# A change to a kernel

A Trainium2 kernel in raw Bass. Each change is traced through the code before it is run; then its result is given, and at the end why.

## The inputs

The reference program's inputs, by name, type and shape:

~~~text
L0_attn_x: float32 [4, 1024, 512]
L0_attn_Wqkv: float32 [512, 1536]
L0_attn_bqkv: float32 [1536]
L0_attn_Wo: float32 [512, 512]
L0_attn_bo: float32 [512]
L0_ffn_router_weight: float32 [16, 512]
L0_ffn_e_bias: float32 [16]
L0_ffn_w_up: float32 [16, 512, 256]
L0_ffn_w_down: float32 [16, 256, 512]
L0_ffn_shared_up: float32 [512, 1024]
L0_ffn_shared_down: float32 [1024, 512]
L0_c: float32 [4, 512]
L0_wmod: float32 [512, 3072]
~~~

## The kernel

This version passes the check below. Parts that the changes do not touch are left out, as marked.

~~~python
import concourse.bass as bass
from concourse import mybir
from contextlib import ExitStack
P = 128
D = 512
KC = D // P
H, DH = 16, 32
NB, S = 4, 1024
T = NB * S
NT = S // P
SCALE = float(DH) ** -0.5
MASKED = -10000.0 / SCALE
NEG = -1e30
EPS = 1e-5
PRIMED = 1
SA, CA1, GA, SB, CB1, GB, GABO = range(7)
def setup_phase(nc, K):
    f32 = mybir.dt.float32
    ALU, ACT = mybir.AluOpType, mybir.ActivationFunctionType
    ctx = ExitStack()
    with ctx:
        sb = lambda n, s, d=f32: ctx.enter_context(nc.sbuf_tensor(n, s, d))
# ... lines 23 to 36 left out
        pm = [ctx.enter_context(nc.psum_tensor(f"pmod{i}", [P, 512], f32)) for i in range(7)]
# ... lines 38 to 42 left out
        block = ctx.enter_context(nc.Block())
        @block.sync
        def _(sp):
# ... lines 46 to 51 left out
            sp.dma_start(bo4[:, :], K.bo.rearrange("(a n) -> a n", a=1).broadcast_to([NB, D])).then_inc(w_in, 16)
# ... lines 53 to 59 left out
        def _(pool):
# ... lines 61 to 67 left out
            nc.gpsimd.affine_select(out=K.ident[:, :], in_=K.ident[:, :], compare_op=ALU.not_equal, fill=1.0, base=0,
                                    pattern=[[-1, P]], channel_multiplier=1).then_inc(consts, 1)
            nc.gpsimd.affine_select(out=K.mask[:, 512 - P:512], in_=K.mask[:, 512 - P:512], compare_op=ALU.is_ge, fill=NEG, base=0,
# ... lines 71 to 83 left out
        def _(dve):
# ... lines 85 to 90 left out
            nc.vector.tensor_tensor(silu[:, :, :], cT[:, :, :], sig[:, :, :], ALU.mult).then_inc(silu_done, 1)
# ... lines 92 to 97 left out
            for i, src in ((0, 2), (1, 5)):
                dve.wait_ge(mag_done, i + 1)
                nc.vector.tensor_scalar(sgn[:, i, :], pm[src][0:NB, :], 0.0, 0.5, ALU.is_ge, ALU.subtract).then_inc(step, 1)
            dve.wait_ge(step, 6)
            for i, kind in ((0, GA), (1, GB)):
                nc.vector.scalar_tensor_tensor(modr[:, kind, :], mag[:, i, :], 0.5, sgn[:, i, :], ALU.max, ALU.mult)\
# ... lines 104 to 108 left out
            nc.vector.tensor_tensor(modr[:, GABO, :], modr[:, GA, :], bo4[:, :], ALU.mult).then_inc(step, 1)
            for k in range(KC):
                dve.wait_ge(hi_done, k + 1)
                nc.vector.tensor_tensor(K.wlo[:, k, :], wraw[:, k, :], K.whi[:, k, :].bitcast(f32), ALU.subtract)
# ... lines 113 to 133 left out
def attention_phase(nc, K):
    f32, f32r = mybir.dt.float32, mybir.dt.float32r
    ALU, ACT, AX = mybir.AluOpType, mybir.ActivationFunctionType, mybir.AxisListType
    NPAIR = H // 2
# ... lines 138 to 171 left out
    TOTAL = {k: ring.count(k) for k in set(ring)}
    assert len(ring) % 3 == 0, len(ring)
    ctx = ExitStack()
    with ctx:
        sb = lambda n, s, d=f32: ctx.enter_context(nc.sbuf_tensor(n, s, d))
        sem = lambda n: ctx.enter_context(nc.semaphore(n))
# ... lines 178 to 182 left out
        with nc.sbuf_tensor("xt", [P, NT, D], f32) as xt:
# ... lines 184 to 198 left out
        pb = lambda n, s: ctx.enter_context(nc.psum_tensor(n, s, f32))
# ... lines 200 to 231 left out
        block = ctx.enter_context(nc.Block())
        @block.sync
        def _(sp):
            with sp.Fori(0, NB) as b:
                for p in range(NPAIR):
                    if p >= NSLOT:
                        sp.wait_ge(sc_done, b * (NPAIR * NST) + NST * (p - NSLOT + 1))
                        apart(sp)
# ... lines 240 to 249 left out
                sp.dma_start(ga_bc[:, :], K.modd[bass.ds(b, 1), GA, :].broadcast_to([P, D])).then_inc(mod2_in, 16)
                sp.dma_start(gabo_bc[:, :], K.modd[bass.ds(b, 1), GABO, :].broadcast_to([P, D])).then_inc(mod2_in, 16)
                for j in range(NT):
                    if j >= 2:
                        sp.wait_ge(x1_ready, b * NT + j - 1 + PRIMED)
                    sp.dma_start(xr[:, j % 2, :], K.x[bass.ds(b * S + OUT[j] * P, P), :]).then_inc(xr_in[j % 2], 16)
                    if j >= 1:
                        sp.wait_ge(x1_ready, b * NT + j + PRIMED)
                        sp.dma_start(K.x1d[bass.ds(b * S + OUT[j - 1] * P, P), :], u[:, (j - 1) % 2, :]).then_inc(x1_out[(j - 1) % 2], 16)
                sp.wait_ge(x1_ready, b * NT + NT + PRIMED)
                sp.dma_start(K.x1d[bass.ds(b * S + OUT[NT - 1] * P, P), :], u[:, (NT - 1) % 2, :]).then_inc(x1_out[(NT - 1) % 2], 16)
# ... lines 261 to 263 left out
        def _(pool):
            def ln_rstd(f, j):
                pool.wait_ge(mv_ready, f * NT + j + 1)
                apart(pool)
# ... lines 268 to 270 left out
            def upper_off(b, p, s):
# ... lines 272 to 275 left out
                apart(pool)
                t = pr[:, g % PRB, :, off:off + P]
                nc.gpsimd.affine_select(out=t, in_=t, compare_op=ALU.is_ge, fill=0.0, base=0,
                                        pattern=[[0, 2], [1, P]], channel_multiplier=-1).then_inc(tri_done, 1)
            def normalise(b, n):
# ... lines 281 to 283 left out
                nc.gpsimd.tensor_tensor(t, t, oD[:, c, :], ALU.mult).then_inc(o_norm, 1)
# ... lines 285 to 310 left out
        def _(act):
# ... lines 312 to 328 left out
            def mt_evac(b, p):
                for z, c in enumerate(CHUNKS):
                    if z == 0 and p >= NSLOT:
                        act.wait_ge(sc_done, b * NPAIR * NST + NST * (p - NSLOT + 1))
                        apart(act)
# ... lines 334 to 356 left out
            def load_rows(f):
                with nc.allow_non_contiguous_dma(reason="512 numbers by partition"):
                    for i, kind in ((0, SA), (1, CA1)):
                        for k in range(KC):
                            act.dma_start(mod_t[:, i, k:k + 1], K.modd[bass.ds(f, 1), kind, k * P:(k + 1) * P].rearrange("a p -> p a"))\
                                .then_inc(mod_in, 16)
                for i in range(NT // 2):
                    act.dma_start(xt[:, 2 * i:2 * i + 2, :], K.x[bass.ds(f * S + i * 2 * P, 2 * P), :].rearrange("(j p) d -> p j d", p=P))\
# ... lines 365 to 404 left out
        def _(dve):
            def ln_stats(b, j):
# ... lines 407 to 412 left out
                apart(dve)
                nc.vector.bn_aggr(mv[:, j % 2, :], stats[:, j % 2, :]).then_inc(mv_ready, 1)
            def ln_norm(b, j):
                dve.wait_ge(rstd_ready, b * NT + j + 1)
                nc.vector.tensor_scalar(xt[:, j, :], xt[:, j, :], mv[:, j % 2, 0:1], rstd[:, j % 2, 1:2],
                                        ALU.subtract, ALU.mult).then_inc(xn_ready, 1)
            def split(f, j):
# ... lines 420 to 422 left out
                nc.vector.tensor_tensor(hlo[:, j, :, :], h[:, j % 2, :, :], hhi[:, :, j * P:(j + 1) * P].bitcast(f32),
                                        ALU.subtract).then_inc(hlo_ready, 1)
            def p_low(b, hg, some):
                for n in some:
# ... lines 427 to 429 left out
                    nc.vector.scalar_tensor_tensor(st[:, 2 * which + 1, c * CH:(c + 1) * CH], bank[:, :],
                                                   K.bias[:, which * KC + hg:which * KC + hg + 1],
                                                   st[:, 2 * which, c * CH:(c + 1) * CH].bitcast(f32),
                                                   ALU.add, ALU.subtract).then_inc(p_lo, 1)
            def m_reduce(b, p, n):
# ... lines 435 to 437 left out
                if k0 <= qt * P < k0 + w:
                    apart(dve)
# ... lines 440 to 444 left out
                else:
                    nc.vector.tensor_reduce(mx[:, heads[0]:heads[-1] + 1, qt, part],
                                            bank[:, 0:len(heads) * w].rearrange("p (e k) -> p e k", e=len(heads)),
                                            AX.X, ALU.max).then_inc(m_red, 1)
            def m_rows(b, p):
                base = b * NPAIR * 3 + p * 3
                dve.wait_ge(m_red, b * NPAIR * NM + (p + 1) * NM)
                nc.vector.tensor_tensor(mx[:, :, 4:NT, 0], mx[:, :, 4:NT, 0], mx[:, :, 4:NT, 1], ALU.max).then_inc(mstep, 1)
                dve.wait_ge(mstep, base + 1)
                nc.vector.tensor_scalar(negm[:, :, :], mx[:, :, :, 0].rearrange("p e t -> p t e"), MASKED, -1.0, ALU.max, ALU.mult)\
                    .then_inc(mstep, 1)
                dve.wait_ge(mstep, base + 2)
                nc.vector.tensor_copy(mhi[:, :, :], negm[:, :, :]).then_inc(mstep, 1)
                dve.wait_ge(mstep, base + 3)
                dve.wait_ge(mt_done, b * 16 + 2 * p + PRIMED)
                nc.vector.tensor_copy(S_t[:, :, 0::32], mhi[:, :, :].bitcast(f32))
                nc.vector.tensor_tensor(S_t[:, :, 1::32], negm[:, :, :], mhi[:, :, :].bitcast(f32), ALU.subtract).then_inc(s_ready, 1)
# ... lines 462 to 476 left out
            def batch(b, more):
# ... lines 478 to 499 left out
                for j in range(NT):
# ... lines 501 to 503 left out
                    nc.vector.tensor_tensor(u[:, j % 2, :], bank[:, :], ga_bc[:, :], ALU.mult).then_inc(u_ready, 1)
# ... lines 505 to 513 left out
        def _(pe):
            def bank_for(b, kind, n, more=True):
# ... lines 516 to 519 left out
                else:
# ... lines 521 to 524 left out
                    done = b * TOTAL[before] + positions[before].index(old) + 1
                    if before == "hT":
                        pe.wait_ge(h_ready, done + NT)
                    elif before == "w":
                        pe.wait_ge(u_ready, done + PRIMED)
                    else:
                        pe.wait_ge(freed[before], done)
# ... lines 532 to 565 left out
            def m_transpose(b, p):
                for z, c in enumerate(CHUNKS):
                    bank = bank_for(b, "mt", 2 * p + z)
                    pe.wait_ge(s_ready, b * NPAIR + p + 1)
                    apart(pe)
# ... lines 571 to 649 left out
def apart(eng):
    eng.nop(nofuse=True)
class Kept:
    pass
def program_a(nc, K, ctx):
    f32, f32r, bf16 = mybir.dt.float32, mybir.dt.float32r, mybir.dt.bfloat16
    sb = lambda n, s, d=f32: ctx.enter_context(nc.sbuf_tensor(n, s, d))
    K.ident = sb("ident", [P, P])
    K.expo = sb("expo", [P, 4])
    a = ExitStack()
    with a:
        sb = lambda n, s, d=f32: a.enter_context(nc.sbuf_tensor(n, s, d))
        K.whi = sb("whi", [P, KC, 3 * D], f32r)
        K.wlo = sb("wlo", [P, KC, 3 * D], f32r)
        K.wo = sb("wo_sb", [P, KC, D])
        K.bias = sb("bias", [P, 3 * KC])
        K.mask = sb("mask", [P, 512])
        K.V = sb("V", [P, NT * D + DH])
        K.S = sb("S", [P, NT, 64])
        K.stk = sb("stk", [P, NSLOT, 2, 2, S], f32r)
        with nc.sbuf_tensor("ones_row", [P, S // 4], f32) as K.ones_row:
            setup_phase(nc, K)
        attention_phase(nc, K)
E = 16
# ... lines 674 to 676 left out
EI = 256
EC = EI // P
CH = 512
TPC = CH // P
NCH = T // CH
T_FROM = FC - TPC
NTILE = T // P
REGION = T + P
NET = (2 * T + E * (P - 1)) // P
DUMMY = E * REGION
ROWS = DUMMY + P
AHEAD = 3
XR = 4
WR = 8
RAW = 3
WX = KC * EI
WN = WX + EC * D
SLOT = 2 * WX
assert WX == EC * D
def fetch_weights(nc, K, e):
    z = e % RAW
    nc.gpsimd.dma_start(K.raw[:, z, 0:WX].rearrange("p (k n) -> p k n", k=KC),
# ... lines 699 to 714 stand in the diff
    nc.gpsimd.tensor_tensor(dn[:, :, 1, :], K.raw[:, z, WX:WN].rearrange("p (k n) -> p k n", k=EC),
                            dn[:, :, 0, :].bitcast(mybir.dt.float32), mybir.AluOpType.subtract).then_inc(K.w_ready, 1)
def shared_phase(nc, K):
    f32, f32r, bf16, u32 = mybir.dt.float32, mybir.dt.float32r, mybir.dt.bfloat16, mybir.dt.uint32
    ALU, ACT, AX = mybir.AluOpType, mybir.ActivationFunctionType, mybir.AxisListType
    ctx = ExitStack()
    with ctx:
        sb = lambda n, s, d=f32: ctx.enter_context(nc.sbuf_tensor(n, s, d))
        pb = lambda n, s: ctx.enter_context(nc.psum_tensor(n, s, f32))
        sem = lambda n: ctx.enter_context(nc.semaphore(n))
        xb, h2 = [None, None], [None, None]
        for par in range(2):
            xb[par], h2[par] = sb(f"xb{par}", [P, TPC, D]), sb(f"h2_{par}", [P, TPC, D])
        ahi = sb("ahi", [P, FC, CH], f32r)
        alo = sb("alo", [P, FC, CH], f32r)
        dn_own = sb("dn_own", [P, FC - 2, D])
        turned = sb("turned", [P, 2, 2, KC, CH], f32r)
        thi, tlo = turned[:, :, 0, :, :], turned[:, :, 1, :, :]
        bc = sb("bc", [P, 2, 3, D])
        stats = sb("stats2", [P, TPC, 6])
        mv = sb("mv2", [P, TPC, 2])
# ... lines 736 to 757 left out
        upb = [pb(f"up{i}", [P, CH]) for i in range(2)]
        dnb = [pb(f"dn{i}", [P, D]) for i in range(2)]
        xb_in = [sem(f"xb_in{i}") for i in range(2)]
        bc_in = [sem(f"bc_in{i}") for i in range(2)]
        bn, mv_ready, var_eps, rstd_ready = sem("bn2"), sem("mv2_ready"), sem("var_eps2"), sem("rstd2_ready")
        h2_scaled, h2_ready = sem("h2_scaled"), sem("h2_ready")
        t_done, thi_ready, tlo_ready = sem("t2_done"), sem("thi_ready"), sem("tlo_ready")
        r_done, s_ready, step = sem("r_done"), sem("sig_ready"), sem("route_step")
        chosen_ready, place_done, slots_ready = sem("chosen_ready"), sem("place_done"), sem("slots_ready")
        sent = [sem(f"sent{i}") for i in range(2)]
        up_done, relu_ready, sq_ready, ahi_ready, alo_ready = (sem(n) for n in
            ("up_done", "relu_ready", "sq_ready", "ahi_ready", "alo_ready"))
        dn_done, y_scaled, y_ready = sem("dn_done"), sem("y_scaled"), sem("y_ready")
        y_out = [sem(f"y_out{i}") for i in range(2)]
        K.rwhi = sb("rwhi", [P, KC, E], f32r)
        K.rwlo = sb("rwlo", [P, KC, E], f32r)
        K.ebias = sb("ebias", [P, E])
        K.order = sb("order", [P, E])
        K.region = sb("region", [P, E])
        K.gtri = sb("gtri", [P, NG, NG])
        K.tri = sb("tri", [P, P], bf16)
        K.ones = sb("ones", [P, P], bf16)
        kf, jf, ef = sb("kf", [P, NTILE]), sb("jf", [P, 1]), sb("ef", [P, E])
        k_i, j_i, e_i = (sq[:, 0, at:at + n].bitcast(mybir.dt.int32) for at, n in ((0, NTILE), (NTILE, 1), (2 * NTILE, E)))
        scratch = bc[:, 0, :, :].rearrange("p a d -> p (a d)")
# ... lines 783 to 790 stand in the diff
                  (slice(2, 4), h2[1][:, :, :].rearrange("p j d -> p (j d)").rearrange("p (k n) -> p k n", k=2))]
        dn_raw = [(slice(0, FC - 2), dn_own[:, :, :]), (slice(FC - 2, FC), y[:, :, :])]
        raw_in, rw_in, hi_done, lo_done, rw_t, rw_split = (sem(n) for n in
            ("c_raw_in", "rw_in", "c_hi_done", "c_lo_done", "rw_t", "rw_split"))
        dn_in, dn_hi, dn_lo, rw_hi, zero_out, zeroed, consts = (sem(n) for n in ("dn_in", "dn_hi", "dn_lo", "rw_hi", "zero_out", "c_zeroed", "c_consts"))
        lg_copied, lt_done = sem("lg_copied"), sem("lt_done")
        iotas, table_step, pads_known, padded = sem("iotas"), sem("table_step"), sem("pads_known"), sem("padded")
        in_columns, in_rows = sem("in_columns"), sem("in_rows")
        block = ctx.enter_context(nc.Block())
        def rounds(first, loop, chunk):
            first()
            with loop as i:
                chunk(2 * i, 0, i)
                chunk(2 * i + 1, 1, i + 1)
            chunk(NCH - 2, 0, NB - 1)
            chunk(NCH - 1, 1, None)
        @block.sync
        def _(sp):
            def load_tile(r, par, j):
                sp.dma_start(xb[par][:, j, :], K.x1d[bass.ds(r * CH + j * P, P), :]).then_inc(xb_in[par], 16)
            def load_rows(b, par):
                sp.dma_start(bc[:, par, :, :], K.modd[bass.ds(b, 1), SB:GB + 1, :].broadcast_to([P, 3, D])).then_inc(bc_in[par], 16)
            def first():
                sp.dma_start(rw_raw, K.rw).then_inc(rw_in, 16)
                sp.dma_start(K.ebias[:, :], K.eb.rearrange("(a n) -> a n", a=1).broadcast_to([P, E])).then_inc(rw_in, 16)
# ... lines 816 to 828 left out
            def chunk(q, par, b):
                more = not isinstance(q, int)
                if not more and q == NCH - 1:
                    sp.wait_ge(pads_known, 1)
                    for e in range(E):
                        row = sp.value_load(K.padi[0:1, e:e + 1], min_val=e * REGION, max_val=e * REGION + T)
                        sp.dma_start(K.xs[bass.ds(row, P), :], zero[:, :]).then_inc(padded, 16)
                for j in range(TPC):
                    sp.wait_ge(y_ready, q * TPC + j + 1 + PRIMED)
                    sp.dma_start(K.part[bass.ds(q * CH + j * P, P), :], y[:, j % 2, :]).then_inc(y_out[j % 2], 16)
# ... lines 839 to 850 left out
        def _(pool):
            def inverse_deviation(r):
                pool.wait_ge(mv_ready, r * TPC + TPC)
                apart(pool)
                nc.gpsimd.tensor_scalar(rstd[:, 0, :], mv[:, :, 1], EPS, None, ALU.add).then_inc(var_eps, 1)
                pool.wait_ge(var_eps, r + 1)
                nc.gpsimd.tensor_tensor(rstd[:, 1, :], rstd[:, 0, :], K.expo[:, 0:TPC], ALU.pow).then_inc(rstd_ready, 1)
            def low(q, m):
                pool.wait_ge(ahi_ready, q * FC + m + 1)
                nc.gpsimd.tensor_tensor(alo[:, m, :], sq[:, m % 2, :], ahi[:, m, :].bitcast(f32), ALU.subtract).then_inc(alo_ready, 1)
            def send(par, n):
                c, j = n // TPC, n % TPC
                nc.gpsimd.indirect_dma_start(out=K.xs, out_offset=bass.IndirectOffsetOnAxis(ap=slotu[:, par, c, j:j + 1], axis=0),
                                             in_=h2[par][:, j, :], in_offset=None).then_inc(sent[par], 16)
            def chunk(q, par, b):
                n = 0
                for m in range(FC):
                    if b is None and 1 <= m <= RAW:
                        fetch_weights(nc, K, m - 1)
                    low(q, m)
                    if m == 1 and b is not None:
                        inverse_deviation(q + 1)
                    if m == 2:
                        pool.wait_ge(slots_ready, q + 1)
                        apart(pool)
                    for _ in range((0, 0, 1, 1, 1, 1, 2, 2)[m]):
                        send(par, n)
                        n += 1
# ... lines 879 to 886 stand in the diff
                    if j == TPC - 1:
                        pool.wait_ge(sent[par], (q - par) * (TPC * 16) + TPC * 2 * 16)
                        apart(pool)
                    pool.wait_ge(y_scaled, q * TPC + j + 1 + PRIMED)
                    nc.gpsimd.tensor_tensor(y[:, j % 2, :], y[:, j % 2, :], xb[par][:, j, :], ALU.add).then_inc(y_ready, 1)
            def first():
                nc.gpsimd.iota(k_i, pattern=[[P, NTILE]], base=0, channel_multiplier=0).then_inc(iotas, 1)
                nc.gpsimd.iota(j_i, pattern=[[1, 1]], base=0, channel_multiplier=1).then_inc(iotas, 1)
                nc.gpsimd.iota(e_i, pattern=[[1, E]], base=0, channel_multiplier=0).then_inc(iotas, 1)
                nc.gpsimd.memset(zero[:, :], 0.0).then_inc(zeroed, 1)
                nc.gpsimd.memset(K.tri[:, :], 1.0).then_inc(zeroed, 1)
                nc.gpsimd.memset(K.ones[:, :], 1.0)
                nc.gpsimd.memset(K.expo[:, :], -0.5).then_inc(zeroed, 1)
                pool.wait_ge(zeroed, 3)
                nc.gpsimd.affine_select(out=K.tri[:, :], in_=K.tri[:, :], compare_op=ALU.is_gt, fill=0.0, base=0,
                                        pattern=[[1, P]], channel_multiplier=-1).then_inc(consts, 1)
                inverse_deviation(0)
                pool.wait_ge(dn_hi, 1)
                for ks, at in dn_raw:
                    last = nc.gpsimd.tensor_tensor(K.dnlo[:, ks, :], at, K.dnhi[:, ks, :].bitcast(f32), ALU.subtract)
                last.then_inc(dn_lo, 1)
# ... lines 908 to 950 left out
        def _(dve):
            STEPS_R = 32
            def ln_stats(r, par, b):
# ... lines 954 to 957 left out
                apart(dve)
                for j in range(TPC):
                    nc.vector.bn_aggr(mv[:, j, :], stats[:, j, :]).then_inc(mv_ready, 1)
            def ln_norm(r, par, b, j):
# ... lines 962 to 965 left out
                nc.vector.scalar_tensor_tensor(hj, xb[par][:, j, :], mv[:, j, 0:1], bc[:, par, 1, :], ALU.subtract, ALU.mult)\
                    .then_inc(h2_scaled, 1)
                dve.wait_ge(h2_scaled, r * TPC + j + 1)
                nc.vector.scalar_tensor_tensor(hj, hj, rstd[:, 1, j:j + 1], bc[:, par, 0, :], ALU.mult, ALU.add).then_inc(h2_ready, 1)
            def low(r, par, j):
                dve.wait_ge(thi_ready, r * TPC + j + 1)
                nc.vector.tensor_tensor(tlo[:, par, :, j * P:(j + 1) * P], tp[j % 2][:, :, :],
                                        thi[:, par, :, j * P:(j + 1) * P].bitcast(f32), ALU.subtract).then_inc(tlo_ready, 1)
# ... lines 974 to 980 left out
            def route(r, par):
                n[0] = 0
                then = step_of(r)
                tt, ts, red = nc.vector.tensor_tensor, nc.vector.tensor_scalar, nc.vector.tensor_reduce
                dve.wait_ge(s_ready, r + 1 + PRIMED)
                then(tt(sbias[:, :, :], s_[:, :, :], K.ebias[:, :].unsqueeze(1).broadcast_to([P, TPC, E]), ALU.add))
                v = sbias[:, :, :].rearrange("p t (g a b) -> p t g a b", a=2, b=2)
                tt(g2[:, 0, :, :], v[:, :, :, 0, 0], v[:, :, :, 0, 1], ALU.max)
                tt(g2[:, 1, :, :], v[:, :, :, 1, 0], v[:, :, :, 1, 1], ALU.max)
                tt(g2[:, 2, :, :], v[:, :, :, 0, 0], v[:, :, :, 0, 1], ALU.min)
                then(tt(g2[:, 3, :, :], v[:, :, :, 1, 0], v[:, :, :, 1, 1], ALU.min))
                tt(g2[:, 4, :, :], g2[:, 0, :, :], g2[:, 1, :, :], ALU.min)
                tt(g2[:, 5, :, :], g2[:, 2, :, :], g2[:, 3, :, :], ALU.max)
                then(tt(g2[:, 0, :, :], g2[:, 0, :, :], g2[:, 1, :, :], ALU.max))
                then(tt(g2[:, 1, :, :], g2[:, 4, :, :], g2[:, 5, :, :], ALU.max))
                then(tt(g2[:, 2, :, :], g2[:, 0, :, :], g2[:, 1, :, :], ALU.add))
                gi = g2[:, 2, :, :].unsqueeze(2).broadcast_to([P, TPC, NG, NG])
                gj = g2[:, 2, :, :].unsqueeze(3).broadcast_to([P, TPC, NG, NG])
                tt(cmp[:, 0], gi, gj, ALU.is_gt)
                then(tt(cmp[:, 1], gi, gj, ALU.is_equal))
                then(tt(cmp[:, 1], cmp[:, 1], K.gtri[:, :, :].unsqueeze(1).broadcast_to([P, TPC, NG, NG]), ALU.mult))
                then(tt(cmp[:, 0], cmp[:, 0], cmp[:, 1], ALU.add))
                then(red(rank[:, :, :], cmp[:, 0], AX.X, ALU.add))
                then(ts(rank[:, :, :], rank[:, :, :], float(2), None, ALU.is_lt))
                masked = m16[:, 0, :, :]
                then(tt(masked.rearrange("p t (g i) -> p t g i", i=GSZ), sbias[:, :, :].rearrange("p t (g i) -> p t g i", i=GSZ),
                        rank[:, :, :].unsqueeze(3).broadcast_to([P, TPC, NG, GSZ]), ALU.mult))
                order = K.order[:, :].unsqueeze(1).broadcast_to([P, TPC, E])
                for c in range(2):
                    then(red(top[:, 0, :, 0], masked, AX.X, ALU.max))
                    then(tt(m16[:, 1, :, :], masked, top[:, 0, :, :].broadcast_to([P, TPC, E]), ALU.is_equal))
                    then(tt(m16[:, 1, :, :], m16[:, 1, :, :], order, ALU.mult))
                    then(red(top[:, 1, :, 0], m16[:, 1, :, :], AX.X, ALU.max))
                    nc.vector.tensor_copy(K.choice[:, c, bass.ds(r * TPC, TPC)], top[:, 1, :, 0])
                    then(tt(oh[:, c, :, :], order, top[:, 1, :, :].broadcast_to([P, TPC, E]), ALU.is_equal))
                    if c == 0:
                        then(nc.vector.scalar_tensor_tensor(m16[:, 0, :, :], oh[:, 0, :, :], -3e38, masked, ALU.mult, ALU.add))
                nc.vector.tensor_tensor(chosen[:, :, :], oh[:, 0, :, :], oh[:, 1, :, :], ALU.add).then_inc(chosen_ready, 1)
                for c in range(2):
                    last = tt(m16[:, 1 + c, :, :], oh[:, c, :, :], s_[:, :, :], ALU.mult)
                then(last)
                red(ws[:, 0, :], m16[:, 1, :, :], AX.X, ALU.add)
                then(red(ws[:, 1, :], m16[:, 2, :, :], AX.X, ALU.add))
                then(tt(ws[:, 2, :], ws[:, 0, :], ws[:, 1, :], ALU.add))
                then(ts(ws[:, 2, :], ws[:, 2, :], 1e-20, None, ALU.add))
                then(nc.vector.reciprocal(ws[:, 3, :], ws[:, 2, :]))
                for c in range(2):
                    tt(K.wts[:, c, bass.ds(r * TPC, TPC)], ws[:, c, :], ws[:, 3, :], ALU.mult)
            def place_rows(r, par):
                then = step_of(r)
                tt, red = nc.vector.tensor_tensor, nc.vector.tensor_reduce
                dve.wait_ge(place_done, r + 1)
                then(tt(place[:, :, :], pl[:, 0:TPC * E].rearrange("p (t e) -> p t e", e=E),
                        K.count[:, :].unsqueeze(1).broadcast_to([P, TPC, E]), ALU.add))
                then(tt(K.count[:, :], K.count[:, :], pl[:, TPC * E:(TPC + 1) * E], ALU.add))
                then(tt(place[:, :, :], place[:, :, :], K.region[:, :].unsqueeze(1).broadcast_to([P, TPC, E]), ALU.add))
                for c in range(2):
                    last = tt(m16[:, 1 + c, :, :], place[:, :, :], oh[:, c, :, :], ALU.mult)
                then(last)
                for c in range(2):
                    last = red(slotf[:, c, :], m16[:, 1 + c, :, :], AX.X, ALU.add)
                then(last)
                nc.vector.tensor_copy(K.slots[:, :, bass.ds(r * TPC, TPC)], slotf[:, :, :])
                nc.vector.tensor_copy(slotu[:, par, :, :], slotf[:, :, :]).then_inc(slots_ready, 1)
                assert n[0] == STEPS_R, n[0]
            made = [0]
            def table(ins):
                made[0] += 1
                ins.then_inc(table_step, 1)
                dve.wait_ge(table_step, made[0])
            tt, ts, red = nc.vector.tensor_tensor, nc.vector.tensor_scalar, nc.vector.tensor_reduce
            def count_tiles():
                nc.vector.memset(ones_e, 1.0)
                table(tt(more, K.count[:, :].unsqueeze(2).broadcast_to([P, E, NTILE]),
                         kf[:, :].unsqueeze(1).broadcast_to([P, E, NTILE]), ALU.is_gt))
                ts(padf, ef[:, :], float(REGION), None, ALU.mult)
                table(red(ntile, more, AX.X, ALU.add))
                table(tt(padf, padf, K.count[:, :], ALU.add))
                nc.vector.tensor_copy(K.padi[:, :], padf).then_inc(pads_known, 1)
            def place_tiles():
                table(nc.vector.tensor_tensor_scan(ends, ones_e, ntile, 0.0, ALU.mult, ALU.add))
# ... lines 1062 to 1068 stand in the diff
                table(tt(inside, inside, other, ALU.subtract))
# ... lines 1070 to 1081 stand in the diff
                table(tt(rowf[:, 3:4], rowf[:, 3:4], rowf[:, 1:2], ALU.add))
                ts(rowf[:, 3:4], rowf[:, 3:4], float(DUMMY), None, ALU.add).then_inc(in_columns, 1)
            def copy_tables():
                dve.wait_ge(in_rows, 1)
                nc.vector.tensor_copy(K.eid[0:1, :], tp[0][0:1, 0, 0:NET])
                nc.vector.tensor_copy(K.xrow[0:1, :], tp[0][0:1, 1, 0:NET])
                nc.vector.tensor_copy(K.eslot[0:1, :], tp[0][0:1, 2, 0:NET])
            def move_rows():
                bc_ = K.choice[:, :, :].rearrange("p c t -> p (c t)").unsqueeze(2).broadcast_to([P, 2 * NTILE, E])
                bx = lambda a: a.unsqueeze(1).broadcast_to([P, 2 * NTILE, E])
                ts(order_e, ef[:, :], -1.0, float(E), ALU.mult, ALU.add)
                table(ts(shift, base, float(DUMMY), None, ALU.add))
                table(tt(mine, bc_, bx(order_e), ALU.is_equal))
                table(tt(mine, mine, bx(shift), ALU.mult))
                table(red(moved, mine, AX.X, ALU.add))
                table(tt(moved, K.slots[:, :, :].rearrange("p c t -> p (c t)"), moved, ALU.subtract))
                nc.vector.tensor_copy(K.rows[:, :, :].rearrange("p c t -> p (c t)"), moved)
            def square(q, m):
                dve.wait_ge(relu_ready, q * FC + m + 1 + PRIMED)
                if m >= 2:
                    dve.wait_ge(alo_ready, q * FC + m - 1 + PRIMED)
                else:
                    dve.wait_ge(alo_ready, q * FC + PRIMED)
                nc.vector.tensor_tensor(sq[:, m % 2, :], relu[:, m % 2, :], relu[:, m % 2, :], ALU.mult).then_inc(sq_ready, 1)
            def scaled(q, par, j):
                dve.wait_ge(dn_done, q * TPC + j + 1)
                dve.wait_ge(y_out[j % 2], q * (TPC // 2 * 16) + j // 2 * 16 + PRIMED)
                nc.vector.tensor_tensor(y[:, j % 2, :], dnb[j % 2][:, :], bc[:, par, 2, :], ALU.mult).then_inc(y_scaled, 1)
            def first():
                for e in range(E):
                    nc.vector.memset(K.order[:, e:e + 1], float(E - e))
                    nc.vector.memset(K.region[:, e:e + 1], float(e * REGION))
# ... lines 1114 to 1124 left out
                nc.vector.tensor_tensor(K.rwlo[:, :, :], tp[0][:, :, 0:E], K.rwhi[:, :, :].bitcast(f32), ALU.subtract).then_inc(rw_split, 1)
# ... lines 1126 to 1131 left out
                for ks, at in up_raw:
                    last = nc.vector.tensor_tensor(K.uplo[:, ks, :], at, K.uphi[:, ks, :].bitcast(f32), ALU.subtract)
# ... lines 1134 to 1167 left out
        def _(pe):
# ... lines 1169 to 1184 left out
            def logits_by_token(r):
                pe.wait_ge(lg_copied, r + 1)
                apart(pe)
# ... lines 1188 to 1199 left out
            def up(q, par, m):
# ... lines 1201 to 1235 left out
            def chunk(q, par, b):
                for m in range(FC):
                    up(q, par, m)
                    if m == 1:
                        places(q)
                    if b is not None and m >= T_FROM:
                        transposes(q + 1, 1 - par, m - T_FROM)
                pe.wait_ge(dn_lo, 1)
                down(q, 0)
                if b is not None:
                    router(q + 1, 1 - par)
                else:
                    pe.wait_ge(in_columns, 1)
                    for n in range(3):
                        last = nc.tensor.transpose(tp[0][0:1, n, 0:NET], rowf[0:NET, 2 + n:3 + n], K.ident[0:NET, 0:NET])
                    last.then_inc(in_rows, 1)
                down(q, 1, range(FC // 2))
                if b is not None:
                    logits_by_token(q + 1)
                down(q, 1, range(FC // 2, FC))
                down(q, 2)
                down(q, 3)
            rounds(first, pe.Fori(0, NCH // 2 - 1), chunk)
# ... lines 1259 to 1265 stand in the diff
    with ExitStack() as over:
        sb = lambda n, s, d=f32: over.enter_context(nc.sbuf_tensor(n, s, d))
        K.wup_s, K.wdn_s = sb("wup_e", [P, WR * SLOT], f32r), sb("wdn_e", [P, WR * SLOT], f32r)
        K.raw = sb("raw_e", [P, RAW, WN])
    with ExitStack() as a:
        sb = lambda n, s, d=f32: a.enter_context(nc.sbuf_tensor(n, s, d))
        K.uphi = sb("uphi", [P, KC, F], f32r)
        K.uplo = sb("uplo", [P, KC, F], f32r)
# ... lines 1274 to 1280 stand in the diff
    ctx = ExitStack()
    with ctx:
        sb = lambda n, s, d=f32: ctx.enter_context(nc.sbuf_tensor(n, s, d))
        pb = lambda n, s: ctx.enter_context(nc.psum_tensor(n, s, f32))
        sem = lambda n: ctx.enter_context(nc.semaphore(n))
        sb("weights_e", [P, 2 * WR * SLOT + RAW * WN])
        wup, wdn = K.wup_s, K.wdn_s
        w_ready, d_done = K.w_ready, K.d_done
        eid, eslot, xrow, endi = K.eid, K.eslot, K.xrow, K.endi
        x = sb("x_e", [P, XR, D])
        xhi, xlo = sb("xhi_e", [P, 2, KC, P], f32r), sb("xlo_e", [P, 2, KC, P], f32r)
        cross = sb("cross_e", [P, 2, EI])
        h1 = sb("h1_e", [P, EI])
        a = sb("a_e", [P, 2, EI])
        ahi, alo = sb("ahi_e", [P, 2, EC, P], f32r), sb("alo_e", [P, 2, EC, P], f32r)
        y = sb("y_e", [P, XR, D])
        txb = [pb(f"tx{i}", [P, KC, P]) for i in range(2)]
        ub = [pb(f"ue{i}", [P, 512]) for i in range(2)]
        tab = [pb(f"ta{i}", [P, 512]) for i in range(2)]
        db = [pb(f"de{i}", [P, D]) for i in range(2)]
        x_in = [sem(f"xe_in{i}") for i in range(XR)]
# ... lines 1302 to 1305 left out
        block = ctx.enter_context(nc.Block())
        FULL = (NET - AHEAD) // XR * XR
        def rounds(eng, round_):
# ... lines 1309 to 1313 left out
            for j in range(FULL, NET):
# ... lines 1315 to 1317 left out
        def has(j):
            return not known(j) or 0 <= j < NET
# ... lines 1320 to 1323 left out
        def _(sp):
            def load(j, k, s):
                if has(j + k if known(j) else j):
                    t = j + k
                    wait(sp, tx_done, t - XR + 1)
                    row = sp.value_load(xrow[0:1, t:t + 1] if known(t) else xrow[0:1, bass.ds(t, 1)], min_val=0, max_val=ROWS - P)
                    sp.dma_start(x[:, (s + k) % XR, :], K.xs[bass.ds(row, P), :]).then_inc(x_in[(s + k) % XR], 16)
            def store(j, s):
                if has(j):
                    wait(sp, y_ready, j + 1)
                    sp.dma_start(K.ys[bass.ds(j * P, P), :], y[:, s, :]).then_inc(y_out[s], 16)
            sp.sem_inc(d_done, PRIMED)
            for t in range(AHEAD):
                load(t - 2 * AHEAD, 2 * AHEAD, (t - 2 * AHEAD) % XR)
            for j in range(-AHEAD, 0):
                load(j, 2 * AHEAD, j % XR)
            L = (NET - 2 * AHEAD) // XR * XR
            with sp.Fori(0, L // XR) as i:
                for s in range(XR):
                    load(i * XR + s, 2 * AHEAD, s)
                    store(i * XR + s, s)
            for j in range(L, NET):
                load(j, 2 * AHEAD, j % XR)
                store(j, j % XR)
            for s in range(XR):
                sp.wait_ge(y_out[s], 16 * len(range(s, NET, XR)))
        @block.gpsimd
# ... lines 1351 to 1362 stand in the diff
        @block.scalar
        def _(act):
            def round_(j, s):
                if has(j + 3 if known(j) else j):
                    act.wait_ge(tx_done, j + 4)
                    wait(act, u_done, j + 2)
                    nc.scalar.activation(xhi[:, (s + 3) % 2, :, :], txb[(s + 3) % 2][:, :, :], ACT.Copy).then_inc(xhi_ready, 1)
                if has(j + 2 if known(j) else j):
                    act.wait_ge(u_done, j + 3)
                    wait(act, h1_ready, j + 1)
                    nc.scalar.activation(cross[:, s % 2, :], ub[s % 2][:, EI:2 * EI], ACT.Copy).then_inc(cross_ready, 1)
                if has(j + 1 if known(j) else j):
                    act.wait_ge(ta_done, j + 2)
                    wait(act, d_done, j + PRIMED)
                    nc.scalar.activation(ahi[:, (s + 1) % 2, :, :], tab[(s + 1) % 2][:, 0:EC * P].rearrange("p (k t) -> p k t", k=EC), ACT.Copy).then_inc(ahi_ready, 1)
                if has(j):
                    act.wait_ge(d_done, j + 1 + PRIMED)
                    if known(j):
                        wait(act, y_out[s], j // XR * 16)
                    else:
                        act.wait_ge(y_out[s], (j - s) * (16 // XR))
                    nc.scalar.activation(y[:, s, :], db[s % 2][:, :], ACT.Copy).then_inc(y_ready, 1)
            rounds(act, round_)
        @block.vector
        def _(dve):
            def round_(j, s):
                if has(j + 3 if known(j) else j):
                    split = dve.value_load(eid[0:1, j + 3:j + 4] if known(j) else eid[0:1, bass.ds(j + 3, 1)], min_val=2, max_val=2 * E)
                    dve.wait_ge(w_ready, split)
                    apart(dve)
                    dve.wait_ge(xhi_ready, j + 4)
                    z = (s + 3) % 2
                    nc.vector.tensor_tensor(xlo[:, z, :, :], txb[z][:, :, :], xhi[:, z, :, :].bitcast(f32), ALU.subtract).then_inc(xlo_ready, 1)
                if has(j + 2 if known(j) else j):
# ... lines 1397 to 1401 left out
                    nc.vector.scalar_tensor_tensor(a[:, s % 2, :], h1[:, :], 0.0, h1[:, :], ALU.max, ALU.mult).then_inc(a_ready, 1)
                if has(j + 1 if known(j) else j):
                    dve.wait_ge(ahi_ready, j + 2)
                    z = (s + 1) % 2
                    nc.vector.tensor_tensor(alo[:, z, :, :], tab[z][:, 0:EC * P].rearrange("p (k t) -> p k t", k=EC),
                                            ahi[:, z, :, :].bitcast(f32), ALU.subtract).then_inc(alo_ready, 1)
            rounds(dve, round_)
        @block.tensor
        def _(pe):
            slot = {}
            def offset(t):
                at = eslot[0:1, t:t + 1] if known(t) else eslot[0:1, bass.ds(t, 1)]
                return nc.values_load(at, engines=[mybir.EngineType.PE], min_val=0, max_val=(WR - 1) * SLOT,
                                      skip_runtime_bounds_check_because="the table holds multiples of SLOT below WR * SLOT")
            def part(w, at, size, off):
                return w[:, at:at + (WR - 1) * SLOT + size][:, bass.ds(off, size)]
            def round_(j, s):
                if has(j + 2 if known(j) else j):
                    slot[s + 2] = offset(j + 2)
                    w = slot[s + 2]
                if has(j):
                    w_down = slot[s] if s >= 2 else offset(j)
# ... lines 1424 to 1444 left out
                if has(j + 1 if known(j) else j):
                    pe.wait_ge(a_ready, j + 2)
                    wait(pe, alo_ready, j)
                    for k in range(EC):
                        last = nc.tensor.transpose(tab[(s + 1) % 2][:, k * P:(k + 1) * P], a[:, (s + 1) % 2, k * P:(k + 1) * P], K.ident[:, :])
                    last.then_inc(ta_done, 1)
                if has(j):
                    pe.wait_ge(alo_ready, j + 1)
                    wait(pe, y_ready, j - 1)
                    terms = [(a_, h, k) for k in range(EC) for a_, h in ((ahi, 0), (ahi, 1), (alo, 0))]
# ... lines 1455 to 1457 left out
                    last.then_inc(d_done, 1)
            rounds(pe, round_)
def combine_phase(nc, K):
    f32, u32 = mybir.dt.float32, mybir.dt.uint32
    ALU = mybir.AluOpType
    ctx = ExitStack()
    with ctx:
        sb = lambda n, s, d=f32: ctx.enter_context(nc.sbuf_tensor(n, s, d))
        sem = lambda n: ctx.enter_context(nc.semaphore(n))
        gb = sb("gb_f", [P, 2, D])
        base = sb("base_f", [P, 2, TPC, D])
# ... lines 1469 to 1477 left out
        block = ctx.enter_context(nc.Block())
        @block.sync
        def _(sp):
            def load(c, par, b, done):
                if done is not None:
                    sp.wait_ge(z_ready, done)
                sp.dma_start(gb[:, par, :], K.modd[bass.ds(b, 1), GB, :].broadcast_to([P, D])).then_inc(gb_in[par], 16)
                sp.dma_start(base[:, par, :, :], K.part[bass.ds(c * CH, CH), :].rearrange("(j p) d -> p j d", p=P)).then_inc(base_in[par], 16)
            def store(c, par):
                for j in range(TPC):
                    sp.wait_ge(z_ready, c * TPC + j + 1)
                    sp.dma_start(K.out[bass.ds(c * CH + j * P, P), :], z[:, par, j, :]).then_inc(out_sent[par], 16)
# ... lines 1490 to 1502 left out
        def _(pool):
            with pool.Fori(0, NB) as b:
                for par in range(2):
                    pool.wait_ge(idx_ready, 2 * b + par + 1)
                    apart(pool)
                    for j in range(TPC):
                        for c in range(2):
                            nc.gpsimd.indirect_dma_start(out=g[:, par, j, c, :], out_offset=None, in_=K.ys,
                                                         in_offset=bass.IndirectOffsetOnAxis(ap=idx[:, par, c, j:j + 1], axis=0))\
                                .then_inc(g_in[par][j], 16)
        @block.vector
        def _(dve):
            def indices(c, par):
                nc.vector.tensor_copy(w[:, par, :, :], K.wts[:, :, bass.ds(c * TPC, TPC)])
                nc.vector.tensor_copy(idx[:, par, :, :], K.rows[:, :, bass.ds(c * TPC, TPC)]).then_inc(idx_ready, 1)
            def chunk(b, par):
# ... lines 1519 to 1522 left out
                for j in range(TPC):
# ... lines 1524 to 1526 left out
                    nc.vector.tensor_scalar(zj, g[:, par, j, 0, :], w[:, par, 0, j:j + 1], None, ALU.mult).then_inc(first_done, 1)
                    dve.wait_ge(first_done, n + 1)
                    nc.vector.scalar_tensor_tensor(zj, g[:, par, j, 1, :], w[:, par, 1, j:j + 1], zj, ALU.mult, ALU.add).then_inc(both_done, 1)
                    dve.wait_ge(both_done, n + 1)
                    nc.vector.tensor_tensor(zj, zj, gb[:, par, :], ALU.mult).then_inc(gated, 1)
                    dve.wait_ge(gated, n + 1)
                    nc.vector.tensor_tensor(zj, zj, base[:, par, j, :], ALU.add).then_inc(z_ready, 1)
# ... lines 1534 to 1545 left out
def block_kernel(nc, x, Wqkv, bqkv, Wo, bo, rw, eb, wup, wdn, sup, sdn, c, wmod, out):
    f32, u32 = mybir.dt.float32, mybir.dt.uint32
    K = Kept()
    K.x = x.rearrange("b s d -> (b s) d")
    K.out = out.rearrange("b s d -> (b s) d")
    K.Wqkv, K.bqkv, K.Wo, K.bo, K.rw, K.eb, K.wup, K.wdn, K.sup, K.sdn, K.c, K.wmod = (
        Wqkv, bqkv, Wo, bo, rw, eb, wup, wdn, sup, sdn, c, wmod)
    K.modd = nc.dram_tensor("modd", [NB, 7, D], f32, kind="Internal").ap()
    K.x1d = nc.dram_tensor("x1d", [T, D], f32, kind="Internal").ap()
    K.part = nc.dram_tensor("part", [T, D], f32, kind="Internal").ap()
    K.xs = nc.dram_tensor("xs", [ROWS, D], f32, kind="Internal").ap()
    K.ys = nc.dram_tensor("ys", [NET * P, D], f32, kind="Internal").ap()
    with ExitStack() as ctx:
        K.count = ctx.enter_context(nc.sbuf_tensor("count", [P, E], f32))
        K.wts = ctx.enter_context(nc.sbuf_tensor("wts", [P, 2, NTILE], f32))
        K.slots = ctx.enter_context(nc.sbuf_tensor("slots", [P, 2, NTILE], f32))
        K.choice = ctx.enter_context(nc.sbuf_tensor("choice", [P, 2, NTILE], f32))
        K.rows = ctx.enter_context(nc.sbuf_tensor("rows", [P, 2, NTILE], u32))
# ... lines 1564 to 1587 left out
~~~

## The check

Each version is built for the chip and then run in the instruction-level simulator with its race detector on. The run must end, and the outputs must be finite and agree with the reference within bounds. A version can fail by a data race, a semaphore race, a deadlock, NaN or inf, wrong values, a read of memory that it has not written, or a refusal by the build. The simulator fills memory that was never written with NaN and refuses most reads of bytes that still belong to an earlier tile.

## Change 1, to the kernel above

~~~diff
--- before.py
+++ after.py
@@ -699,16 +699,18 @@
                         K.wup[e, :, :].rearrange("(k p) n -> p k n", p=P)).then_inc(K.raw_in[z], 16)
     nc.gpsimd.dma_start(K.raw[:, z, WX:WN].rearrange("p (k n) -> p k n", k=EC),
                         K.wdn[e, :, :].rearrange("(k p) n -> p k n", p=P)).then_inc(K.raw_in[z], 16)
-def split_high(nc, K, e):
-    z, w = e % RAW, e % WR
-    up = K.wup_s[:, w * SLOT:(w + 1) * SLOT].rearrange("p (k h n) -> p k h n", k=KC, h=2)
-    dn = K.wdn_s[:, w * SLOT:(w + 1) * SLOT].rearrange("p (k h n) -> p k h n", k=EC, h=2)
+def slot_views(K, slot):
+    up = K.wup_s[:, bass.ds(slot, SLOT)].rearrange("p (k h n) -> p k h n", k=KC, h=2)
+    dn = K.wdn_s[:, bass.ds(slot, SLOT)].rearrange("p (k h n) -> p k h n", k=EC, h=2)
+    return up, dn
+def split_high(nc, K, e, slot):
+    z = e % RAW
+    up, dn = slot_views(K, slot)
     nc.gpsimd.tensor_copy(up[:, :, 0, :], K.raw[:, z, 0:WX].rearrange("p (k n) -> p k n", k=KC)).then_inc(K.whi_ready, 1)
     nc.gpsimd.tensor_copy(dn[:, :, 0, :], K.raw[:, z, WX:WN].rearrange("p (k n) -> p k n", k=EC)).then_inc(K.whi_ready, 1)
-def split_low(nc, K, e):
-    z, w = e % RAW, e % WR
-    up = K.wup_s[:, w * SLOT:(w + 1) * SLOT].rearrange("p (k h n) -> p k h n", k=KC, h=2)
-    dn = K.wdn_s[:, w * SLOT:(w + 1) * SLOT].rearrange("p (k h n) -> p k h n", k=EC, h=2)
+def split_low(nc, K, e, slot):
+    z = e % RAW
+    up, dn = slot_views(K, slot)
     nc.gpsimd.wait_ge(K.whi_ready, 2 * e + 2)
     nc.gpsimd.tensor_tensor(up[:, :, 1, :], K.raw[:, z, 0:WX].rearrange("p (k n) -> p k n", k=KC),
                             up[:, :, 0, :].bitcast(mybir.dt.float32), mybir.AluOpType.subtract).then_inc(K.w_ready, 1)
@@ -783,8 +785,9 @@
         more = scratch[:, 0:E * NTILE].rearrange("p (e k) -> p e k", k=NTILE)
         mine = scratch[:, 0:2 * NTILE * E].rearrange("p (n e) -> p n e", e=E)
         own = scratch[:, 2 * NTILE * E:]
-        ntile, ones_e, ends, starts, base, inside, other, padf, order_e, shift, rowf = (own[:, n * E:(n + 1) * E] for n in range(11))
-        moved = own[:, 11 * E:11 * E + 2 * NTILE]
+        ntile, ones_e, ends, starts, base, inside, other, padf, order_e, shift, rowf, rank_e, slot_e, pick = (own[:, n * E:(n + 1) * E] for n in range(14))
+        moved = own[:, 14 * E:14 * E + 2 * NTILE]
+        gone = scratch[:, 0:E * E].rearrange("p (e f) -> p e f", f=E)
         rw_raw = relu[0:E, 0, :]
         zero = sb("zero", [P, D])
         up_raw = [(slice(0, 2), xb[1][:, :, :].rearrange("p j d -> p (j d)").rearrange("p (k n) -> p k n", k=2)),
@@ -879,8 +882,8 @@
                 for j in range(TPC):
                     if b is None and j < EARLY:
                         pool.wait_ge(K.raw_in[j], 32)
-                        split_high(nc, K, j)
-                        split_low(nc, K, j)
+                        split_high(nc, K, j, 0)
+                        split_low(nc, K, j, 0)
                     if b is None and EARLY <= j < 2 * EARLY:
                         pool.wait_ge(K.w_ready, 2 * (j - EARLY) + 2)
                         fetch_weights(nc, K, j - EARLY + RAW)
@@ -1062,7 +1065,20 @@
                 table(tt(starts, ends, ntile, ALU.subtract))
                 table(ts(base, starts, -float(P), -float(DUMMY), ALU.mult, ALU.add))
                 table(nc.vector.scalar_tensor_tensor(base, ef[:, :], float(REGION), base, ALU.mult, ALU.add))
-                nc.vector.tensor_scalar(K.endi[:, :], ends, float(PRIMED), None, ALU.add)
+                table(ts(pick, ntile, 1.0, None, ALU.min))
+                table(nc.vector.tensor_tensor_scan(rank_e, ones_e, pick, 0.0, ALU.mult, ALU.add))
+                table(tt(rank_e, rank_e, pick, ALU.subtract))
+                table(ts(slot_e, rank_e, float(WR), None, ALU.is_ge))
+                for r in range(2 * WR, E, WR):
+                    table(nc.vector.scalar_tensor_tensor(slot_e, rank_e, float(r), slot_e, ALU.is_ge, ALU.add))
+                ts(pick, rank_e, float(WR), None, ALU.add)
+                table(nc.vector.scalar_tensor_tensor(slot_e, slot_e, -float(WR), rank_e, ALU.mult, ALU.add))
+                ts(slot_e, slot_e, float(SLOT), None, ALU.mult)
+                table(tt(gone, rank_e.unsqueeze(2).broadcast_to([P, E, E]), pick.unsqueeze(1).broadcast_to([P, E, E]), ALU.is_ge))
+                nc.vector.tensor_copy(K.wslot[:, :], slot_e)
+                table(tt(gone, gone, ntile.unsqueeze(1).broadcast_to([P, E, E]), ALU.mult))
+                table(red(pick, gone, AX.X, ALU.add))
+                nc.vector.tensor_scalar(K.endi[:, :], pick, float(PRIMED), None, ALU.add)
             def find_tiles():
                 ts(inside, starts, jf[:, 0:1], None, ALU.is_le)
                 table(ts(other, ends, jf[:, 0:1], None, ALU.is_le))
@@ -1070,12 +1086,11 @@
                 red(rowf[:, 2:3], other, AX.X, ALU.add)
                 table(red(rowf[:, 0:1], inside, AX.X, ALU.add))
                 table(ts(rowf[:, 2:3], rowf[:, 2:3], float(E - 1), None, ALU.min))
+                tt(pick, inside, slot_e, ALU.mult)
                 table(tt(other, inside, base, ALU.mult))
             def list_tiles():
                 red(rowf[:, 1:2], other, AX.X, ALU.add)
-                table(ts(rowf[:, 4:5], rowf[:, 2:3], float(WR), -float(WR), ALU.is_ge, ALU.mult))
-                table(tt(rowf[:, 4:5], rowf[:, 4:5], rowf[:, 2:3], ALU.add))
-                ts(rowf[:, 4:5], rowf[:, 4:5], float(SLOT), None, ALU.mult)
+                red(rowf[:, 4:5], pick, AX.X, ALU.add)
                 table(ts(rowf[:, 2:3], rowf[:, 2:3], 2.0, 2.0, ALU.mult, ALU.add))
                 table(ts(rowf[:, 3:4], jf[:, :], float(P), None, ALU.mult))
                 table(tt(rowf[:, 3:4], rowf[:, 3:4], rowf[:, 0:1], ALU.mult))
@@ -1259,7 +1274,7 @@
 def program_c(nc, K, ctx):
     f32, f32r, bf16 = mybir.dt.float32, mybir.dt.float32r, mybir.dt.bfloat16
     i32 = mybir.dt.int32
-    K.padi, K.endi = (ctx.enter_context(nc.sbuf_tensor(n, [P, E], i32)) for n in ("padi", "endi"))
+    K.padi, K.endi, K.wslot = (ctx.enter_context(nc.sbuf_tensor(n, [P, E], i32)) for n in ("padi", "endi", "wslot"))
     K.eid, K.eslot, K.xrow = (ctx.enter_context(nc.sbuf_tensor(n, [P, NET], i32)) for n in ("eid", "eslot", "xrow"))
     K.raw_in = [ctx.enter_context(nc.semaphore(f"raw_e_in{i}")) for i in range(RAW)]
     K.whi_ready, K.w_ready, K.d_done = (ctx.enter_context(nc.semaphore(n)) for n in ("whi_e_ready", "we_ready", "de_done"))
@@ -1274,7 +1289,7 @@
         K.dnhi = sb("dnhi", [P, FC, D], f32r)
         K.dnlo = sb("dnlo", [P, FC, D], f32r)
         shared_phase(nc, K)
-EARLY = 2
+EARLY = 1
 def expert_phase(nc, K):
     f32, f32r, i32 = mybir.dt.float32, mybir.dt.float32r, mybir.dt.int32
     ALU, ACT, AX = mybir.AluOpType, mybir.ActivationFunctionType, mybir.AxisListType
@@ -1351,12 +1366,13 @@
         def _(pool):
             for e in range(EARLY, E):
                 pool.wait_ge(K.raw_in[e % RAW], (e // RAW + 1) * 32)
-                if e >= WR:
-                    done = pool.value_load(endi[0:1, e - WR:e - WR + 1], min_val=1, max_val=NET + 1)
-                    pool.wait_ge(d_done, done)
-                    apart(pool)
-                split_high(nc, K, e)
-                split_low(nc, K, e)
+                done = pool.value_load(endi[0:1, e:e + 1], min_val=1, max_val=NET + 1)
+                pool.wait_ge(d_done, done)
+                apart(pool)
+                slot = pool.value_load(K.wslot[0:1, e:e + 1], min_val=0, max_val=(WR - 1) * SLOT)
+                pool.wait_ge(K.w_ready, 2 * e)
+                split_high(nc, K, e, slot)
+                split_low(nc, K, e, slot)
                 if e + RAW < E:
                     pool.wait_ge(K.w_ready, 2 * e + 2)
                     fetch_weights(nc, K, e + RAW)
~~~

### Trace

1. Hunks in order.
 - `slot_views`, `split_high`, `split_low`: the SBUF window in `wup_s`/`wdn_s` becomes `bass.ds(slot, SLOT)`, with `slot` passed in instead of `e % WR`.
 - `own` is cut into 14 pieces (`rank_e`, `slot_e`, `pick` are new), `moved` shifts, and `gone` is a new view on `scratch[0:256]`.
 - The early splits pass slot 0.
 - `place_tiles` computes ranks, slots, a new `K.endi` and a new `K.wslot`.
 - `find_tiles` and `list_tiles` take column 4 of `rowf` from `inside * slot_e`.
 - `K.wslot` [P, 16] int32 is allocated.
 - `EARLY` goes from 2 to 1.
 - The pool's expert loop waits on `d_done` for every `e`, loads the slot into a register, and waits `w_ready >= 2*e`.

2. Sizes. `scratch` is 3*512 = 1536 floats and `own` starts at 2*32*16 = 1024, leaving 512. The pieces take 14*16 = 224 and `moved` 64, so 288 fit. `gone` takes floats 0..255, under `more` (16*32 = 512). `more` was last read by `table(red(ntile, more, ...))`, which is waited on. `mine` is written later, in `move_rows`. All of `own` lies in `bc[:, 0, 2, :]`, where `padf` and the others were already placed. That row serves only chunks of parity 0, and the tables use it after them. `K.wslot` adds 64 bytes per partition; the total cannot be formed, and the growth is small.

3. Are the new DVE steps ordered where they depend on each other?
 - `pick = min(ntile, 1)` is tabled, the scan is tabled, and `rank_e - pick` is tabled: the exclusive count of non-empty experts.
 - `slot_e = rank >= 8` is tabled; `range(16, 16, 8)` is empty.
 - `ts(pick, rank_e, WR, add)` has no wait of its own, but the tabled `slot_e` instruction follows it before `gone` reads `pick`. The Trainium skill's PSUM page states that the VectorE queue is strict FIFO, so that later completion covers it.
 - `ts(slot_e, SLOT)` is covered the same way by the tabled `gone` before the copy to `K.wslot`.
 - `pick` is overwritten by `red` after `gone`'s reader is waited on, and `endi` reads it after that wait.
 - The untabled `endi` read precedes `find_tiles`, whose tabled instructions stand before `tt(pick, inside, slot_e)`.
 No step is left open.

4. Are the numbers right? Rank 0 gives slot 0; rank 7 gives 7*2048 = 14336; rank 8 gives 8 - 8 = 0; rank 15 gives 14336. All are exact in fp32, and the largest plus 2048 is 16384 = WR*SLOT. `gone[e, f]` is `rank[e] >= rank[f] + 8`; multiplied by `ntile[f]` and summed over f it counts the tiles of all experts eight or more ranks earlier. `endi` lies in 1..NET+1, inside the bounds of `value_load`.

5. Column 4. `inside` is one-hot for a real tile, since an empty expert has `starts == ends`. `pick` is untabled but is followed by the tabled `other` product, so `red(rowf[:, 4:5], pick)` is safe. Later tabled instructions and the `in_columns` increment cover that reduction before PE transposes it. For a tile past the last real one, `inside` is all zero, so the slot is 0, while `eid` is min(16, 15)*2 + 2 = 32. DVE waits for `w_ready >= 32` for that tile, so every slot write has ended. Slot 0 was written by expert 0, so the data is initialised and finite, and the row is DUMMY.

6. Early phase. With `EARLY = 1`, j = 0 waits `raw_in[0] >= 32` and splits expert 0 into slot 0. Rank 0 is expert 0's rank whatever the routing, so slot 0 matches the table. At j = 1 the pool waits `w_ready >= 2` and fetches expert 3 into raw slot 0, whose readers have ended. Slot 0 was already written at this point before the change, so no new overlaid bytes are touched. Slot 1 is now first written in the expert phase.

7. Expert loop, first trip: e = 1 waits `raw_in[1] >= 32` and `endi` = 1, loads the slot, waits `w_ready >= 2`, splits, waits `w_ready >= 4` and fetches expert 4. At e = 3 it waits `raw_in[0] >= 64`, served by the early fetch of 3. At e = 15 `raw_in[0]` must reach 6*32 = 192, from experts 0, 3, 6, 9, 12 and 15. Fetches cover 0..2, 3, then 4..15 once each.

8. Can the wait for `d_done >= 1` be met by different increments? SP executes `sp.sem_inc(d_done, PRIMED)` before any of its loads, and PE's first `d_done` follows from a loaded tile through `x_in`, `tx_done` and on to `alo_ready`. The prime therefore always comes first, and 1 + n always means n tiles.

9. Does an empty expert clobber live weights? Take expert 3 empty with rank 3 and expert 4 with rank 3: both write slot 3. Expert 3's writes and its low reads finish before `pool.wait_ge(K.w_ready, 8)` lets expert 4 begin. The GPSIMD page of the Trainium skill warns that consecutive Pool instructions are not a barrier between cores; this wait supplies one. The slot's earlier owner has rank r - 8, and its last tile is counted in `endi`. PE's `d_done` follows that tile's last matmul, and matmuls complete in order. No real tile selects an empty expert's weights, and trailing empties have rank R, whose slot's last owner is also waited for.

10. Deadlock? DVE in round j waits for the weights of tile j+3 before later work. If that tile has rank r, seven non-empty experts stand between it and rank r-8, so rank r-8's last tile is at most j-5. DVE's last work for tile j-5 was done in round j-6. Empty experts ask only for equal or earlier ranks, so the pool cannot wait on a blocked tile. The dummy tiles give the same distance.

11. Legality. `bass.ds` with a register value followed by slicing is used on SBUF elsewhere (`K.slots`, the PE `part`). Here the low subtraction has a register-placed output and input; both offsets are multiples of 4 bytes and the partition dimension is untouched. Pool touches only SBUF. The loop now makes 30 register loads on Pool, in straight-line code; the register limit is not in the printed lines. The wait after the second `value_load` is a constant one.

12. Weighing. No fault was found in ordering, counts or values. The riskiest new access is the register-placed split write into a slot that an empty expert shares or PE still reads; `pool.wait_ge(d_done, done)` and `pool.wait_ge(K.w_ready, 2 * e)` close it. What remains open is mostly builder handling of the dynamic views. The forecast is a pass.

Verdict before the run: it passes the check (chance of passing: 80 in 100).

### Result

The version passed the check. It also gave the right result on a Trainium2 chip.

## Why change 1 passed

A near version failed with a data race:

~~~text
RaceCondition: Single-core race (core 0)
WRITE(wup_e) without proper synchronization with prior op READ(wup_e) which is Pool instruction #703, but this WRITE is only synchronized with Pool instructions through #702.
Prior Instruction I-13063 :  PL TensorTensor out=[dt.float32r@wup_e_set:R[Pool_tmp_13068][[16384, 128], [512, 4], [1, 256]]] in=[dt.float32@raw_e_set+2048:[[6144, 128], [1, 1024]], dt.float32@wup_e_set:R[Pool_tmp_13057][[16384, 128], [512, 4], [1, 256]]] op=AluOpType.subtract  update:S[we_ready]++1
[cut]
~~~

From that version to this one:

~~~diff
--- before.py
+++ after.py
@@ -1371,4 +1371,5 @@
                 apart(pool)
                 slot = pool.value_load(K.wslot[0:1, e:e + 1], min_val=0, max_val=(WR - 1) * SLOT)
+                pool.wait_ge(K.w_ready, 2 * e)
                 split_high(nc, K, e, slot)
                 split_low(nc, K, e, slot)
~~~

The riskiest place is a slot reused by consecutive experts. `slot_views` now takes the slot from a register, and an empty expert has the same rank, hence the same slot, as the next one. With `w = e % WR` consecutive experts had different slots.

The line that keeps it right is `pool.wait_ge(K.w_ready, 2 * e)`: each expert adds 2 to `w_ready`, so expert e starts only after the low halves of all earlier experts.

The near version lacks only that line. Its message names a Pool subtraction reading `wup_e` at a register offset, and a later write ordered only through #702, likely the copy covered by `whi_ready`. The raw offset 2048 equals WN, so z = 1. Among experts with e % 3 = 1, only 13 lacks a following `w_ready` wait: `e + RAW < E` holds up to e = 12. The pair is therefore likely expert 13's low half and expert 14's high copy. Whether the two offsets were equal in that run, or were treated as possibly equal, is not printed.

The deciding rule is the message's: a write needs synchronisation past the earlier reader, here on the same engine. The GPSIMD page says that Pool program order is no barrier between different cores; here both instructions cover the same partitions from partition 0, so the rule applied is the message's, not that page's case. The printed version passed both the simulator and the chip.

The trace in hindsight. The forecast was right. Step 9 decided it, naming the wait that orders a slot's next writer after the previous expert's low reads. No step on ordering or counts is false. Step 11 overstates its precedents: the printed `K.slots` lines and `part` apply no slice after `bass.ds`, so the rearranged and sliced register views were new. Step 9's example, experts 3 and 4, is also covered by the wait for `2 * e + 2` before `fetch_weights`; the new line alone binds at e = 14 and 15, which the trace did not separate. The counts recompute: 14*16 + 64 = 288, 7*2048 = 14336, 15*2 = 30, tile j-5. Steps 2 and 8 rest partly on left-out lines (chunk order, PE waits on loaded tiles). The result settles step 11's doubt that the build takes 30 register loads and the register-placed views.

To carry over. When a fixed buffer slot becomes a register value, check that every write waits for the previous iteration's readers even on the same engine, including the last iterations, where a conditional prefetch and its wait drop out.
